# A change to a kernel

A Trainium2 kernel in raw Bass. Each change is traced through the code before it is run; then its result is given, and at the end why.

## The inputs

From the reference program:

~~~python
kernel_name = 'mk_vit_tower_d2_tok_img1024_r4_f31a0e'
~~~

The reference program's inputs, by name, type and shape:

~~~text
x: float32 [32, 64, 64, 3]
L0_tok_weight: float32 [256, 768]
L0_attn_Wq: float32 [1024, 256]
L0_attn_Wk: float32 [1024, 256]
L0_attn_Wv: float32 [1024, 256]
L0_attn_Wo: float32 [256, 1024]
L0_ffn_gate: float32 [256, 8]
L0_ffn_experts_w1: float32 [8, 256, 1024]
L0_ffn_experts_w2: float32 [8, 1024, 256]
L0_ffn_experts_w3: float32 [8, 256, 1024]
L1_attn_wq: float32 [256, 256]
L1_attn_wk: float32 [256, 256]
L1_attn_wv: float32 [256, 256]
L1_attn_wo: float32 [256, 256]
L1_attn_rf: float32 [64, 16]
L1_ffn_Wg: float32 [256, 8]
L1_ffn_alpha: float32 [8]
L1_ffn_ln_w: float32 [8, 256]
L1_ffn_ln_b: float32 [8, 256]
L1_ffn_fc1_w: float32 [8, 256, 1024]
L1_ffn_fc1_b: float32 [8, 1024]
L1_ffn_fc2_w: float32 [8, 1024, 256]
L1_ffn_fc2_b: float32 [8, 256]
~~~

## The kernel

This version passes the check below. Parts that the changes do not touch are left out, as marked.

~~~python
from contextlib import ExitStack
import concourse.bass as bass
import numpy as np
from concourse import mybir
F32 = mybir.dt.float32
I32 = mybir.dt.int32
U32 = mybir.dt.uint32
BF16 = mybir.dt.bfloat16
ALU = mybir.AluOpType
ACT = mybir.ActivationFunctionType
AX = mybir.AxisListType
P = 128
IMAGES, SIDE, CH, PATCH = 32, 64, 3, 16
SEQ = (SIDE // PATCH) ** 2
TOK = IMAGES * SEQ
NT = TOK // P
D = 256
KD = D // P
PD = CH * PATCH * PATCH
KP = PD // P
EMBED_SCALE = D**0.5 / PD**0.5
LN_EPS = 1e-5
# ... lines 23 to 25 left out
CLAMP = 50.0
H1, DH1, FEAT = 16, 16, 64
HC = P // DH1
HT = HC // 2
SLOT = [HT * (i // 2 % 2) + 2 * (i // 4) + i % 2 for i in range(HC)]
HEAD_IN = [SLOT.index(i) for i in range(HC)]
E = 8
FF = 1024
KF = FF // P
CAP = 160
CT = CAP - P
PART = P // KD
HF = KF // 2
LEAST = 96
OVER = -(-(TOK - CAP) // P)
ROWS = CAP + OVER * P
# ... lines 42 to 44 left out
VEC = 3 * KD + KF
W1X = W1 + VEC
SECOND = (2 * KD * FF, KD * FF)
C_ID, C_CAUSAL, C_IMAGE, C_BEFORE, C_ONE = 0, P, 2 * P, 3 * P, 4 * P
C_ROW0, C_IOTA, C_HEAD, C_ROUND = 5 * P, 5 * P + E, 5 * P + 2 * E, 5 * P + 3 * E
C_SLOT = C_ROUND + 1
C_ALL = C_SLOT + CAP
TWO_PI = 2.0 * np.pi
SIN_SCALE = 6.283178
ROUND = 1.5 * 2.0**23
RSQRT_MAGIC = 0x5F3759DF - 2**31
ROOT_SCALE = (256.0 / 3.0)**2
ONCE = (LN_EPS, ROOT_SCALE)
TWICE = ((1.0 + LN_EPS) * ROOT_SCALE, LN_EPS**2 * ROOT_SCALE)
# ... lines 59 to 73 left out
def build(nc, x_d, tokw_d, wq0_d, wk0_d, wv0_d, wo0_d, gate0_d, blob0_d, w1_d, rf_d, gate1_d,
          alpha_d, blob1_d, vec1_d, const_d, out_d, slots_d):
    with ExitStack() as ctx:
        def sb(name, shape, dt=F32):
            return ctx.enter_context(nc.sbuf_tensor(name, shape, dt))
        def sem(name):
            return ctx.enter_context(nc.semaphore(name))
        ps = ctx.enter_context(nc.psum_tensor("ps", [P, 8, 512], F32))
        const = sb("const", [P, C_ALL])
        ident = const[:, C_ID:C_ID + P]
# ... lines 84 to 102 left out
        area_y = sb("area_y", [P, 2 * NT * D])
        xnT = area_y[:, 0:KD * TOK].rearrange("p (t k n) -> p t k n", t=NT, k=KD)
        xin = area_y[:, KD * TOK:].rearrange("p (t d) -> p t d", t=NT)
        yg = area_y[:].rearrange("p (j t d) -> p j t d", j=2, t=NT)
        stats = sb("stats", [P, NT, 6])
# ... lines 108 to 138 left out
        gap = sb("gap", [P, NT])
        tg = sb("tg", [P, NT])
        g2 = sb("g2", [P, 2, NT])
        rowf = sb("rowf", [P, NT, E])
        prod = sb("prod", [P, 2, NT, E])
        slotf = sb("slotf", [P, 2, NT])
        slot = sb("slot", [P, 2, NT], I32)
        al2 = sb("al2", [P, 2, NT])
        mostf = sb("mostf", [P, 1])
        most = sb("most", [P, 2], I32)
        cols = sb("cols", [P, 2 * E], I32)
        hot = sb("hot", [P, 2, NT, CAP])
        back = sb("back", [P, TOK])
        back_more = sb("back_more", [P, TOK])
        last = sb("last", [P, 2, NT])
        g_last = sb("g_last", [P, NT])
        beyond = sb("beyond", [P, NT])
        xe = sb("xe", [P, 2, 2, D])
        xeT = sb("xeT", [P, 2, KD, CAP])
        act_g = sb("act_g", [P, 4, CAP])
        hid = sb("hid", [P, KF, CAP])
        x_parts = xeT[:].rearrange("p s k n -> p (s k n)").bitcast(BF16).rearrange(
            "p (s h k n) -> p s h k n", s=2, h=2, k=KD)
        h_parts = hid[:].rearrange("p f n -> p (f n)").bitcast(BF16).rearrange("p (f h n) -> p f h n", f=KF, h=2)
        w_high = wslot[:].rearrange("p s n -> p (s n)").bitcast(BF16).rearrange("p (s n t) -> p s n t", s=2, t=2)[
            :, :, :, 1]
        zero = hid[:].rearrange("p a b -> p (a b)")[:, 0:E * ROWS * D // P // 8]
        yT = sb("yT", [P, KD, CAP])
        ye = sb("ye", [P, 2, 2, D])
        area_q = sb("area_q", [P, NT * KD * 2 * P + NT * H1 * (DH1 + 1) + 2 * 4 * P])
        o = NT * KD * 2 * P
        qkT1 = area_q[:, 0:o].rearrange("p (t c j n) -> p t c j n", t=NT, c=KD, j=2)
        vs1 = area_q[:, o:o + NT * H1 * (DH1 + 1)].rearrange("p (t h d) -> p t h d", t=NT, h=H1)
        am = area_q[:, o + NT * H1 * (DH1 + 1):].rearrange("p (b a n) -> p b a n", b=2, a=4)
        qks = sb("qks", [P, NT, 2, H1])
        w_low1 = (area_q[:, 0:SECOND[0]].bitcast(BF16).rearrange("p (s n) -> p s n", s=2),
                  area_w[:, W0:W0 + SECOND[1]].bitcast(BF16).rearrange("p (s n) -> p s n", s=2))
        w_low2 = area_w[:, 0:KF * D].bitcast(BF16).rearrange("p (s n) -> p s n", s=2)
        dn = sb("dn", [P, 4, H1])
        on1 = sb("on1", [P, D])
        x_ld = [sem(f"x_ld{t}") for t in range(NT)]
        tokw2_ld = sem("tokw2_ld")
# ... lines 181 to 188 left out
            def __init__(self, eng, done):
                self.eng, self.done, self.n, self.guesses = eng, done, 0, 0
            def step(self, ins):
                ins.then_inc(self.done, 1)
                self.n += 1
                self.eng.wait_ge(self.done, self.n)
        guess_ready, rstd_ready = sem("guess_ready"), sem("rstd_ready")
        outer_guess = sem("outer_guess")
        def norm_stats(dve, st, t, src, ready, twice=False):
            st.step(nc.vector.bn_stats(stats[:, t, :], src[:, t, :]))
            st.step(nc.vector.bn_aggr(mv[:, t, :], stats[:, t, :]))
            if twice:
                st.step(nc.vector.tensor_scalar(var[:, t:t + 1], mv[:, t, 1:2], *TWICE, ALU.mult, ALU.add))
            else:
                st.step(nc.vector.tensor_scalar(var[:, t:t + 1], mv[:, t, 1:2], *ONCE, ALU.add, ALU.mult))
            nc.vector.tensor_scalar(rstd[:, t:t + 1].bitcast(I32), var[:, t:t + 1].bitcast(I32), -0.5,
                                    float(RSQRT_MAGIC), ALU.mult, ALU.add).then_inc(ready, 1)
        def norm_apply(eng, t, src, dst, done):
            eng.tensor_scalar(dst[:, t, :], src[:, t, :], mv[:, t, 0:1], rstd[:, t:t + 1],
                              ALU.subtract, ALU.mult).then_inc(done, 1)
        def refine(eng, work, step, t, done):
            y, v, w = rstd[:, t:t + 1], var[:, t:t + 1], work
            step(eng.tensor_scalar(w, y, v, y, ALU.mult, ALU.mult))
            step(eng.tensor_scalar(y, w, -3.0, y, ALU.add, ALU.mult))
            step(eng.tensor_scalar(w, y, v, y, ALU.mult, ALU.mult))
            step(eng.tensor_scalar(w, w, -40.0 / 3.0, w, ALU.add, ALU.mult))
            done(eng.tensor_scalar(y, w, 80.0, y, ALU.add, ALU.mult))
        def norm_tile(dve, st, t, src, dst, done):
            norm_stats(dve, st, t, src, guess_ready)
            st.guesses += 1
            dve.wait_ge(guess_ready, st.guesses)
            refine(nc.vector, newton[:, 0, :], st.step, t, st.step)
            norm_apply(nc.vector, t, src, dst, done)
        def outer_roots(st):
            v, y, w = outer_var[:], outer_rstd[:], outer_work[:]
            st.step(nc.vector.tensor_scalar(v, mv[:, :, 1], *ONCE, ALU.add, ALU.mult))
            st.step(nc.vector.tensor_scalar(y.bitcast(I32), v.bitcast(I32), -0.5, float(RSQRT_MAGIC), ALU.mult, ALU.add))
            st.step(nc.vector.tensor_tensor(w, y, y, ALU.mult))
            st.step(nc.vector.tensor_tensor(w, w, v, ALU.mult))
            st.step(nc.vector.scalar_tensor_tensor(y, w, -3.0, y, ALU.add, ALU.mult))
            st.step(nc.vector.tensor_tensor(w, y, y, ALU.mult))
            st.step(nc.vector.tensor_tensor(w, w, v, ALU.mult))
            st.step(nc.vector.scalar_tensor_tensor(w, w, -40.0 / 3.0, w, ALU.add, ALU.mult))
            st.step(nc.vector.scalar_tensor_tensor(y, w, 80.0, y, ALU.add, ALU.mult))
# ... lines 233 to 242 left out
        T_BANK = 0
        def transpose_pe(pe, n, t, to=ps[:, T_BANK, 0:D]):
            if n in ROUTE_NORM:
                src = h
                pe.wait_ge(wo_taken[ROUTE_NORM.index(n)], t + 1)
            else:
                src = xn
                pe.wait_ge(ln_done[n], t + 1)
            if t:
                pe.wait_ge(T_taken[n], t)
            for k in range(KD):
                mm = nc.tensor.transpose(to[:, k * P:(k + 1) * P], src[:, t, k * P:(k + 1) * P], ident)
            mm.then_inc(T_full[n], 1)
        def transpose_act(act, n, t, source=ps[:, T_BANK, 0:D]):
            act.wait_ge(T_full[n], t + 1)
            nc.scalar.copy(xnT[:, t, :, :].rearrange("p k n -> p (k n)"), source).then_inc(T_taken[n], 1)
        logit_full, sel_ready, place_full, slot_ready, cnt_ready = (
            [sem(f"{n}{m}") for m in range(2)] for n in
            ("logit_full", "sel_ready", "place_full", "slot_ready", "cnt_ready"))
        gap_ready, tanh_ready, gate_sum, centered = (
            sem(n) for n in ("gap_ready", "tanh_ready", "gate_sum", "centered"))
        scattered = sem("scattered")
        hot_ready, back_full = sem("hot_ready"), sem("back_full")
        gathered = [sem(f"gathered{t}") for t in range(NT)]
        before, ones = before_ones[:, 0, :], before_ones[:, 1, :]
        ROUTE_BANK = ((0, 0, 3, 5), (7, 7, 7, 0))
        def route(layer, t, what):
            o = D + (what * NT + t) * E
            return ps[:, ROUTE_BANK[layer][t], o:o + E]
        LOGIT, PLACE = ([[route(layer, t, what) for t in range(NT)] for layer in range(2)] for what in range(2))
        COUNT = [ps[:, ROUTE_BANK[layer][NT - 1], D + 2 * NT * E:D + (2 * NT + 1) * E]
                 for layer in range(2)]
        ROUTE_NORM = (1, 3)
        def logits_pe(pe, layer, t):
            pe.wait_ge(T_taken[ROUTE_NORM[layer]], t + 1)
            for k in range(KD):
                mm = nc.tensor.matmul(LOGIT[layer][t], xnT[:, t, k, :], gates[:, layer, k, :],
                                      start=(k == 0), stop=(k == KD - 1))
            mm.then_inc(logit_full[layer], 1)
        def center_pe(pe):
            pe.wait_ge(small_ld, 96)
            for k in range(KD):
                mm = nc.tensor.matmul(ps[:, 7, 0:2 * E], const[:, C_ONE:C_ONE + P], gates[:, :, k, :],
                                      start=(k == 0), stop=(k == KD - 1))
            mm.then_inc(gate_sum, 1)
        def center_dve(dve):
            dve.wait_ge(gate_sum, 1)
            for k in range(KD):
                nc.vector.scalar_tensor_tensor(gates[:, :, k, :], ps[:, 7, 0:2 * E].rearrange("p (m e) -> p m e", m=2),
                                               -1.0 / D, gates[:, :, k, :], ALU.mult, ALU.add).then_inc(centered, 1)
        def places_pe(pe, layer, t):
            pe.wait_ge(sel_ready[layer], t + 1)
            for u in range(t):
                nc.tensor.matmul(PLACE[layer][t], ones, sel[:, u, :], start=(u == 0), stop=False)
            mm = nc.tensor.matmul(PLACE[layer][t], before, sel[:, t, :], start=(t == 0), stop=True)
            if t == NT - 1:
                for u in range(NT):
                    mm = nc.tensor.matmul(COUNT[layer], ones, sel[:, u, :], start=(u == 0), stop=(u == NT - 1))
            mm.then_inc(place_full[layer], 1)
        def choose_dve(dve, st, layer, t):
            dve.wait_ge(logit_full[layer], t + 1)
            st.step(nc.vector.tensor_copy(lg[:, t, :], LOGIT[layer][t]))
            st.step(nc.vector.max(m8[:, t, :], lg[:, t, :]))
            st.step(nc.vector.max_index(i8[:, t, :], m8[:, t, :], lg[:, t, :]))
            st.step(nc.vector.tensor_copy(i2f[:, t, :], i8[:, t, 0:2]))
            st.step(nc.vector.tensor_tensor(oh[:, :, t, :], const[:, C_IOTA:C_IOTA + E].unsqueeze(1).to_broadcast([P, 2, E]),
                                            i2f[:, t, :].unsqueeze(2).to_broadcast([P, 2, E]), ALU.is_equal))
            nc.vector.tensor_tensor(sel[:, t, :], oh[:, 0, t, :], oh[:, 1, t, :], ALU.add).then_inc(sel_ready[layer], 1)
        def hots_dve(dve, layer, t):
            dve.wait_ge(place_full[layer], t + 1)
            dve.wait_ge(sel_ready[layer], t + 1)
            def one_hot(i, e):
                nc.vector.scalar_tensor_tensor(hot[:, i, t, :], const[:, C_SLOT:], PLACE[layer][t][:, e:e + 1],
                                               sel[:, t, e:e + 1].to_broadcast([P, CAP]), ALU.is_equal,
                                               ALU.mult).then_inc(hot_ready, 1)
            one_hot(0, 0)
            nc.vector.tensor_tensor(rowf[:, t, :], PLACE[layer][t], const[:, C_ROW0:C_ROW0 + E], ALU.add)
            one_hot(1, E - 1)
        def slots_dve(dve, st, layer, t):
            dve.wait_ge(hot_ready, 2 * (layer * NT + t) + 2)
            st.step(nc.vector.tensor_tensor(prod[:, :, t, :], oh[:, :, t, :],
                                            rowf[:, t, :].unsqueeze(1).to_broadcast([P, 2, E]), ALU.mult))
            st.step(nc.vector.tensor_reduce(slotf[:, :, t], prod[:, :, t, :], AX.X, ALU.add))
            nc.vector.tensor_copy(slot[:, :, t], slotf[:, :, t]).then_inc(slot_ready[layer], 1)
        def counts_dve(st, layer):
            st.step(nc.vector.tensor_reduce(mostf[:], COUNT[layer], AX.X, ALU.max))
            nc.vector.tensor_copy(most[:, layer:layer + 1], mostf[:]).then_inc(cnt_ready[layer], 1)
        def cols_dve(layer):
            nc.vector.tensor_scalar(cols[:, layer * E:(layer + 1) * E], COUNT[layer], float(LEAST), float(CAP),
                                    ALU.max, ALU.min).then_inc(cnt_ready[layer], 1)
        def gaps_dve(st, root):
            st.step(nc.vector.tensor_tensor(gap[:], m8[:, :, 0], m8[:, :, 1], ALU.subtract))
            nc.vector.tensor_tensor(gap[:], gap[:], root[:], ALU.mult).then_inc(gap_ready, 1)
        def gates_dve(dve, st, layer):
            dve.wait_ge(tanh_ready, layer + 1)
            nc.vector.tensor_scalar(g2[:, 0, :], tg[:], 0.5, 0.5, ALU.mult, ALU.add).then_inc(dve_step, 1)
            st.n += 1
            st.step(nc.vector.tensor_scalar(g2[:, 1, :], tg[:], -0.5, 0.5, ALU.mult, ALU.add))
            if layer == 1:
                al = alpha[:].unsqueeze(1).to_broadcast([P, NT, E])
                for k in range(2):
                    st.step(nc.vector.tensor_tensor(prod[:, k, :, :], oh[:, k, :, :], al, ALU.mult))
                st.step(nc.vector.tensor_reduce(al2[:], prod[:], AX.X, ALU.add))
                st.step(nc.vector.tensor_tensor(g2[:], g2[:], al2[:], ALU.mult))
            st.step(nc.vector.tensor_scalar(beyond[:], rowf[:, :, E - 1], float((E - 1) * ROWS + CAP), None, ALU.is_ge))
            st.step(nc.vector.tensor_tensor(last[:], g2[:], oh[:, :, :, E - 1], ALU.mult))
            st.step(nc.vector.tensor_tensor(g_last[:], last[:, 0, :], last[:, 1, :], ALU.add))
            st.step(nc.vector.tensor_tensor(g2[:], g2[:], last[:], ALU.subtract))
            st.step(nc.vector.tensor_tensor(last[:], last[:], beyond[:].unsqueeze(1).to_broadcast([P, 2, NT]), ALU.mult))
            st.step(nc.vector.tensor_tensor(g2[:], g2[:], last[:], ALU.add))
        def gates_act(act, layer):
            act.wait_ge(gap_ready, layer + 1)
            nc.scalar.activation(tg[:], gap[:], ACT.Tanh, scale=0.5).then_inc(tanh_ready, 1)
# ... lines 356 to 415 left out
        FILL = {s: n for n, s in enumerate(fills)}
# ... lines 417 to 576 left out
        def scatter(pool, layer, t, src):
            pool.wait_ge(slot_ready[layer], t + 1)
            pool.wait_ge((ln_done[1], xin_ready)[layer], t + 1)
            if layer == 0 and t == 0:
                pool.wait_ge(zeroed, 8 * 16)
            for k in range(2):
                nc.gpsimd.indirect_dma_start(slots_d, bass.IndirectOffsetOnAxis(ap=slot[:, k, t:t + 1], axis=0),
                                             src[:, t, :], None).then_inc(scattered, 16)
        def gather(pool, layer, t):
            for k in range(2):
                nc.gpsimd.indirect_dma_start(yg[:, k, t, :], None, slots_d,
                                             bass.IndirectOffsetOnAxis(ap=slot[:, k, t:t + 1], axis=0)
                                             ).then_inc(gathered[t], 16)
        def gathered_dve(dve, st, layer, t, done=None):
            dve.wait_ge(gathered[t], 32 * (layer + 1))
            for k in range(2):
                ins = nc.vector.scalar_tensor_tensor(h[:, t, :], yg[:, k, t, :], g2[:, k, t:t + 1], h[:, t, :],
                                                     ALU.mult, ALU.add)
                if k == 1 and done is not None:
                    ins.then_inc(done, 1)
                else:
                    st.step(ins)
        LAST_BANK = (3, 5, 1, 2)
        def last_back_dve(dve, st, layer, t):
            dve.wait_ge(back_full, layer * NT + t + 1)
            st.step(nc.vector.scalar_tensor_tensor(h[:, t, :], ps[:, LAST_BANK[t], 0:D], g_last[:, t:t + 1], h[:, t, :],
                                                   ALU.mult, ALU.add))
        slots_v = slots_d.rearrange("(e r) d -> e r d", r=ROWS)
        slots_t = slots_v[:, CAP:ROWS, :].rearrange("e (j r) d -> e j r d", r=P)
        class Pass:
            def __init__(self, name, layer, rows, slots, more):
                self.layer, self.rows = layer, rows
                self.x_load = x_ld[2 * layer:2 * layer + 2] if more else [sem(f"{name}_x_load{s}") for s in range(slots)]
                self.stored = [sem(f"{name}_stored{s}") for s in range(slots)]
                self.xT_full, self.xT_ready = sem(f"{name}_xT_full"), sem(f"{name}_xT_ready")
                self.gu_full, self.g_ready = sem(f"{name}_gu_full"), sem(f"{name}_g_ready")
                if more or layer == 0:
                    self.hid_ready = sem(f"{name}_hid_ready")
                self.y_full, self.yT_ready = sem(f"{name}_y_full"), sem(f"{name}_yT_ready")
                self.z_full, self.z_taken = sem(f"{name}_z_full"), sem(f"{name}_z_taken")
                if more:
                    self.x_high, self.high_ready = sem(f"{name}_x_high"), sem(f"{name}_high_ready")
# ... lines 619 to 621 left out
        def loaded(L, e):
            return 16 * (L * E // 2 + e // 2 + 1)
        def half_of(weights, L, half):
            return weights[:, 0:SECOND[L]].rearrange("p (c f) -> p c f", f=FF)[:, :, half * HF * P:(half + 1) * HF * P]
        over_w = [sem(f"over_w{m}") for m in range(2)]
        main = [Pass(f"main{m}", m, CAP, 2, True) for m in range(2)]
        over = [Pass(f"over{m}", m, P, 1, False) for m in range(2)]
        def rows_in_pe(pe, m, s):
            R = m.rows
            if R > P:
                rest = ps[:, 0, P:P + KD * R].rearrange("p (k n) -> p k n", n=R)[:, :, 0:PART]
                nc.tensor.transpose(rest, xe[:, s, 1, 0:P], ident)
            for k in range(KD):
                mm = nc.tensor.transpose(ps[:, 0, k * R:k * R + P], xe[:, s, 0, k * P:(k + 1) * P], ident)
            mm.then_inc(m.xT_full, 1)
        FIRST_BANK = 1
        def first_rows_pe(pe, layer, t):
            pe.wait_ge(hot_ready, 2 * (layer * NT + t) + 1)
            pe.wait_ge((ln_done[1], xin_ready)[layer], t + 1)
            src = (xn, xin)[layer]
            for k in range(KD):
                mm = nc.tensor.matmul(ps[:, FIRST_BANK + k, 0:CAP], src[:, t, k * P:(k + 1) * P], hot[:, 0, t, :],
                                      start=(t == 0), stop=(t == NT - 1))
            if t == NT - 1:
                mm.then_inc(main[layer].xT_full, 1)
        BACK_BANK = ((6, 7), (6, 5))
        def back_rows_pe(pe, layer, t):
            pe.wait_ge(hot_ready, 2 * (layer * NT + t) + 2)
            main_bank, more_bank = BACK_BANK[layer]
            nc.tensor.transpose(ps[:, main_bank, t * P:(t + 1) * P], hot[:, 1, t, 0:P], ident)
            mm = nc.tensor.transpose(ps[0:CT, more_bank, t * P:(t + 1) * P], hot[:, 1, t, P:CAP], ident)
            if t == NT - 1:
                mm.then_inc(T_full[ROUTE_NORM[layer]], 1)
        def back_rows_act(act, layer):
            main_bank, more_bank = BACK_BANK[layer]
            act.wait_ge(T_full[ROUTE_NORM[layer]], NT + 1)
            nc.scalar.copy(back[:], ps[:, main_bank, :])
            nc.scalar.copy(back_more[0:CT, :], ps[0:CT, more_bank, :]).then_inc(T_taken[ROUTE_NORM[layer]], 1)
        def last_back_pe(pe, m):
            pe.wait_ge(m.z_taken, E + 1)
            for t in range(NT):
                nc.tensor.matmul(ps[:, LAST_BANK[t], 0:D], back[:, t * P:(t + 1) * P], ye[:, 1, 0, :], start=True, stop=False)
                nc.tensor.matmul(ps[:, LAST_BANK[t], 0:D], back_more[0:CT, t * P:(t + 1) * P], ye[0:CT, 1, 1, :],
                                 start=False, stop=True).then_inc(back_full, 1)
        def layers_pe(pe, m, n, s, w):
            R, L = m.rows, m.layer
            hidden = m.g_ready if L == 1 else m.hid_ready
            pe.wait_ge(m.xT_ready, n + 1)
            for f in range(KF):
                pe.wait_ge(hidden, KF * n + f + 1)
                for j in range(2 if L == 0 else 1):
                    for k in range(KD):
                        o = j * KD * FF + k * FF + f * P
                        mm = nc.tensor.matmul(ps[:, 1 + f % 4, j * R:(j + 1) * R], w[:, o:o + P], xeT[:, s, k, 0:R],
                                              start=(k == 0), stop=(k == KD - 1))
                mm.then_inc(m.gu_full, 1)
            base = (2 if L == 0 else 1) * KD * FF
            for d in range(KD):
                for f in range(KF):
                    if d == 0:
                        pe.wait_ge(hidden, KF * n + f + 1 + 4)
                    o = base + f * D + d * P
                    mm = nc.tensor.matmul(ps[:, (5, 7)[d], 0:R], w[:, o:o + P], hid[:, f, 0:R],
                                          start=(f == 0), stop=(f == KF - 1))
                mm.then_inc(m.y_full, 1)
        def rows_out_pe(pe, m, n):
            R = m.rows
            for d in range(KD):
                pe.wait_ge(m.yT_ready, KD * n + d + 1)
                if d == 0:
                    pe.wait_ge(m.z_taken, n + 1)
                mm = nc.tensor.transpose(ps[:, 6, d * P:(d + 1) * P], yT[:, d, 0:P], ident)
                if R > P:
                    mm = nc.tensor.transpose(ps[0:CT, 6, D + d * P:D + (d + 1) * P], yT[:, d, P:R], ident)
            mm.then_inc(m.z_full, 1)
        def expert_act(act, m, n, w):
            R, L = m.rows, m.layer
            for f in range(KF):
                act.wait_ge(m.gu_full, KF * n + f + 1)
                if L == 0:
                    nc.scalar.activation(act_g[:, f % 4, 0:R], ps[:, 1 + f % 4, 0:R], ACT.Silu).then_inc(m.g_ready, 1)
                else:
                    nc.scalar.activation(hid[:, f, 0:R], ps[:, 1 + f % 4, 0:R], ACT.Gelu_apprx_tanh,
                                         bias=w[:, V_B1 + f:V_B1 + f + 1]).then_inc(m.g_ready, 1)
            results_act(act, m, n, w)
        def results_act(act, m, n, w):
            R, L = m.rows, m.layer
            for d in range(KD):
                act.wait_ge(m.y_full, KD * n + d + 1)
                if L == 0:
                    ins = nc.scalar.copy(yT[:, d, 0:R], ps[:, (5, 7)[d], 0:R])
                else:
                    ins = nc.scalar.activation(yT[:, d, 0:R], ps[:, (5, 7)[d], 0:R], ACT.Identity,
                                               bias=w[:, V_B2 + d:V_B2 + d + 1])
                ins.then_inc(m.yT_ready, 1)
        def rows_in_dve(dve, m, n, s, w):
            R, L = m.rows, m.layer
            dve.wait_ge(m.xT_full, n + 1)
            for k in range(KD):
                src = ps[:, 0, k * R:(k + 1) * R]
                if L == 0:
                    ins = nc.vector.tensor_copy(xeT[:, s, k, 0:R], src)
                else:
                    ins = nc.vector.tensor_scalar(xeT[:, s, k, 0:R], src, w[:, V_LNW + k:V_LNW + k + 1],
                                                  w[:, V_LNB + k:V_LNB + k + 1], ALU.mult, ALU.add)
            ins.then_inc(m.xT_ready, 1)
        def hidden_dve(dve, m, n):
            R = m.rows
            for f in range(KF):
                dve.wait_ge(m.g_ready, KF * n + f + 1)
                nc.vector.tensor_tensor(hid[:, f, 0:R], act_g[:, f % 4, 0:R], ps[:, 1 + f % 4, R:2 * R],
                                        ALU.mult).then_inc(m.hid_ready, 1)
        def rows_out_dve(dve, m, n, s, out_free):
            R = m.rows
            dve.wait_ge(m.z_full, n + 1)
            dve.wait_ge(m.stored[s], out_free)
            ins = nc.vector.tensor_copy(ye[:, s, 0, :], ps[:, 6, 0:D])
            if R > P:
                ins = nc.vector.tensor_copy(ye[0:CT, s, 1, :], ps[0:CT, 6, D:2 * D])
            ins.then_inc(m.z_taken, 1)
        width = [nc.tensor.shape_register(s) for s in range(2)]
        def cols_pe(pe, L, e, s):
            filled_slots = pe.value_load(cols[0:1, bass.ds(L * E + e, 1)], min_val=LEAST, max_val=CAP)
            pe.move_shape([width[s]], [[(1, filled_slots)]])
        def product_parts(out, s, high_at, low, low_at, x_high, x_low, first, last, narrow):
            if narrow:
                out, x_high, x_low = (a.shape_from_register(width[s]) for a in (out, x_high, x_low))
            nc.tensor.matmul(out, w_high[:, s, high_at:high_at + P], x_high, start=first, stop=False)
            nc.tensor.matmul(out, w_high[:, s, high_at:high_at + P], x_low, start=False, stop=False)
            return nc.tensor.matmul(out, low[:, s, low_at:low_at + P], x_high, start=False, stop=last)
        BEHIND = 2
        def split_first_pe(pe, m, n, s, before=True, narrow=True, then=True):
            R, L = m.rows, m.layer
            pe.wait_ge(m.xT_ready, n + 1)
            for f in range(KF):
                if f % HF == 0:
                    pe.wait_ge(m.low1_ready, 2 * n + f // HF + 1)
                if f == HF and then:
                    cols_pe(pe, L, n + 1, 1 - s)
                if f == BEHIND and before:
                    rows_out_pe(pe, m, n - 1)
                pe.wait_ge(m.hid_ready, KF * n + f + 1)
                for j in range(2 if L == 0 else 1):
                    for k in range(KD):
                        o = (j * KD + k) * FF + f * P
                        mm = product_parts(ps[:, 1 + f % 4, j * R:(j + 1) * R], s, o, w_low1[L], o,
                                           x_parts[:, s, 0, k, :], x_parts[:, s, 1, k, :], k == 0, k == KD - 1,
                                           narrow)
                mm.then_inc(m.gu_full, 1)
        def split_second_pe(pe, m, n, s, narrow=True):
            R, L = m.rows, m.layer
            pe.wait_ge(m.low2_ready, n + 1)
            for d in range(KD):
                for f in range(KF):
                    if d == 0:
                        pe.wait_ge(m.hid_ready, KF * n + f + 1 + 4)
                    o = f * D + d * P
                    mm = product_parts(ps[:, (5, 7)[d], 0:R], s, SECOND[L] + o, w_low2, o,
                                       h_parts[:, f, 0, :], h_parts[:, f, 1, :], f == 0, f == KF - 1, narrow)
                mm.then_inc(m.y_full, 1)
        def split_expert_act(act, m, n, w):
            R, L = m.rows, m.layer
            def high(f):
                act.wait_ge((m.prod_ready, m.g_ready)[L], KF * n + f + 1 + 4)
                nc.scalar.copy(h_parts[:, f, 0, :], (ps[:, 1 + f % 4, R:2 * R], ps[:, 1 + f % 4, 0:R])[L]
                               ).then_inc(m.high_ready, 1)
            for f in range(KF):
# ... lines 789 to 800 left out
        def split_rows_in_dve(dve, m, n, s, w, both=next_rows):
            dve.wait_ge(m.xT_full, n + 1)
            if m.layer == 1:
# ... lines 804 to 808 left out
                dve.wait_ge(m.x_f32, n + 1)
            high, low = x_parts[:, s, 0, :, :], x_parts[:, s, 1, :, :]
            nc.vector.tensor_copy(high, both).then_inc(m.x_high, 1)
            dve.wait_ge(m.x_high, n + 1)
            nc.vector.tensor_tensor(low, both, high, ALU.subtract).then_inc(m.xT_ready, 1)
        def split_hidden_dve(dve, m, n, between=None):
            L, R = m.layer, m.rows
            def hidden_at(f):
                return ps[:, 1 + f % 4, R:2 * R] if L == 0 else ps[:, 1 + f % 4, 0:R]
            def low(f):
                dve.wait_ge(m.high_ready, KF * n + f + 1)
                nc.vector.tensor_tensor(h_parts[:, f, 1, :], hidden_at(f), h_parts[:, f, 0, :],
                                        ALU.subtract).then_inc(m.hid_ready, 1)
            for f in range(KF):
                if L == 0:
                    dve.wait_ge(m.g_ready, KF * n + f + 1)
                    nc.vector.tensor_tensor(hidden_at(f), act_g[:, f % 4, :], ps[:, 1 + f % 4, R:2 * R],
                                            ALU.mult).then_inc(m.prod_ready, 1)
                if f:
                    low(f - 1)
                if f == BEHIND and between is not None:
                    between()
            low(KF - 1)
        def overflow(eng, L):
            eng.wait_ge(cnt_ready[L], 1)
            return eng.value_load(most[0:1, L:L + 1], min_val=0, max_val=TOK) > CAP
        def moe_pe(pe, L):
            m, o = main[L], over[L]
            def turn_rows(s, count):
                pe.wait_ge(m.x_load[s], 16 + LOADS * count)
                rows_in_pe(pe, m, s)
            more = overflow(pe, L)
            pe.wait_ge(cnt_ready[L], 2)
            split_first_pe(pe, m, 0, 0, before=False, narrow=False)
            turn_rows(1, 1)
            pe.wait_ge(T_taken[ROUTE_NORM[L]], NT + 1)
            split_second_pe(pe, m, 0, 0, narrow=False)
            with pe.Fori(0, E // 2 - 1) as it:
                split_first_pe(pe, m, 2 * it + 1, 1)
                turn_rows(0, it + 1)
                split_second_pe(pe, m, 2 * it + 1, 1)
                split_first_pe(pe, m, 2 * it + 2, 0)
                turn_rows(1, it + 2)
                split_second_pe(pe, m, 2 * it + 2, 0)
            rows_out_pe(pe, m, E - 2)
            split_first_pe(pe, m, E - 1, 1, before=False, then=False)
            split_second_pe(pe, m, E - 1, 1)
            rows_out_pe(pe, m, E - 1)
            with pe.If(more):
                with pe.Fori(0, E) as e:
                    with pe.Fori(0, OVER) as j:
                        pe.wait_ge(o.x_load[0], 16 * (OVER * e + j) + 16)
                        rows_in_pe(pe, o, 0)
                        pe.wait_ge(over_w[L], 16 * e + 16)
                        layers_pe(pe, o, OVER * e + j, 0, wover)
                        rows_out_pe(pe, o, OVER * e + j)
                pe.wait_ge(o.z_taken, E * OVER + 1)
            last_back_pe(pe, m)
        def moe_act(act, L):
            m, o = main[L], over[L]
            back_rows_act(act, L)
            if L == 1:
                act.sem_inc(m.g_ready, 4)
            for n in range(E):
                split_expert_act(act, m, n, vec[:, n, :])
                if n == E - 1:
                    gates_act(act, L)
                results_act(act, m, n, vec[:, n, :])
            with act.If(overflow(act, L)):
                if L == 1:
                    act.sem_inc(o.g_ready, 4)
                with act.Fori(0, E) as e:
                    with act.Fori(0, OVER) as j:
                        expert_act(act, o, OVER * e + j, wover[:, W1:W1X])
        def moe_dve(dve, st, L):
            m, o = main[L], over[L]
            dve.sem_inc(m.z_taken, 1)
            dve.sem_inc(m.hid_ready, 4)
            if L == 0:
                dve.sem_inc(m.prod_ready, 4)
            def rows_of(n, rows=next_rows):
                split_rows_in_dve(dve, m, n, n % 2, vec[:, n, :], rows)
            def rows_out(n):
                rows_out_dve(dve, m, n, n % 2, 32 * (n // 2) + 32)
            cols_dve(L)
# ... lines 894 to 897 left out
                gaps_dve(st, outer_rstd)
            rows_of(1)
            for n in range(1, E - 2):
                split_hidden_dve(dve, m, n)
                rows_of(n + 1)
                rows_out(n - 1)
            split_hidden_dve(dve, m, E - 2, lambda: rows_out(E - 3))
            rows_of(E - 1)
            rows_out(E - 2)
            split_hidden_dve(dve, m, E - 1)
            gates_dve(dve, st, L)
            more = overflow(dve, L)
            rows_out(E - 1)
            with dve.If(more):
                dve.sem_inc(o.z_taken, 1)
                if L == 0:
                    dve.sem_inc(o.hid_ready, 4)
                with dve.Fori(0, E) as e:
                    with dve.Fori(0, OVER) as j:
                        if L == 1:
                            dve.wait_ge(over_w[L], 16 * e + 16)
                        rows_in_dve(dve, o, OVER * e + j, 0, wover[:, W1:W1X])
                        if L == 0:
                            hidden_dve(dve, o, OVER * e + j)
                        rows_out_dve(dve, o, OVER * e + j, 0, 16 * (OVER * e + j) + 16)
        def rows_of(e, first, count):
            return slots_v[bass.ds(e, 1), first:first + count, :].rearrange("o r d -> (o r) d")
        LOADS = 16 * (1 + KD)
        def load_rows(eng, m, e, s):
            eng.dma_start(xe[:, s, 0, :], rows_of(e, 0, P)).then_inc(m.x_load[s], 16)
            for k in range(KD):
                eng.dma_start(xe[k * PART:k * PART + CT, s, 1, 0:P], rows_of(e, P, CT)[:, k * P:(k + 1) * P]
                              ).then_inc(m.x_load[s], 16)
        def low_first(pool, L, e, s):
            for half, ready in enumerate((wa_load[s], wb_load[s])):
                pool.wait_ge(ready, loaded(L, e))
                nc.gpsimd.tensor_tensor(half_of(w_low1[L][:, s, :], L, half), half_of(wslot[:, s, :], L, half),
                                        half_of(w_high[:, s, :], L, half), ALU.subtract).then_inc(main[L].low1_ready, 1)
        def low_second(pool, L, e, s):
            pool.wait_ge(w2_load[s], loaded(L, e))
            o = SECOND[L]
            nc.gpsimd.tensor_tensor(w_low2[:, s, :], wslot[:, s, o:o + KF * D], w_high[:, s, o:o + KF * D],
                                    ALU.subtract).then_inc(main[L].low2_ready, 1)
        def moe_pool(pool, L):
            m, o = main[L], over[L]
# ... lines 943 to 945 left out
            with pool.If(overflow(pool, L)):
                with pool.Fori(0, E) as e:
                    with pool.Fori(0, OVER) as j:
                        n = OVER * e + j
                        pool.wait_ge(o.z_taken, n + 1)
                        pool.dma_start(xe[:, 0, 0, :], slots_t[bass.ds(e, 1), bass.ds(j, 1), :, :].rearrange(
                            "a b r d -> (a b r) d")).then_inc(o.x_load[0], 16)
                pool.wait_ge(o.stored[0], 16 * E * OVER + 16)
            for s in range(2):
                pool.wait_ge(m.stored[s], 32 * (E // 2 - s) + 32)
        def load_first(sp, L, blob, e, s, half):
            sp.dma_start(half_of(wslot[:, s, :], L, half), half_of(one_expert(blob, e), L, half)
                         ).then_inc((wa_load, wb_load)[half][s], 16)
        def load_second(sp, L, blob, e, s):
            width = (W0, W1)[L]
            sp.dma_start(wslot[:, s, SECOND[L]:width], one_expert(blob, e)[:, SECOND[L]:width]).then_inc(w2_load[s], 16)
        def moe_sp(sp, L, blob, width, next_blob=None):
            m, o = main[L], over[L]
            for s in range(2):
                sp.sem_inc(m.stored[s], 32)
            def store_rows(e, s):
                sp.wait_ge(m.z_taken, e + 1 + 1)
                sp.dma_start(rows_of(e, 0, P), ye[:, s, 0, :]).then_inc(m.stored[s], 16)
                sp.dma_start(rows_of(e, P, CT), ye[0:CT, s, 1, :]).then_inc(m.stored[s], 16)
            sp.wait_ge(scattered, 16 * 2 * NT * (L + 1))
            load_rows(sp, m, 1, 1)
# ... lines 972 to 981 left out
            with sp.If(overflow(sp, L)):
                sp.sem_inc(o.stored[0], 16)
                with sp.Fori(0, E) as e:
                    sp.wait_ge(o.z_taken, OVER * e + 1)
                    sp.dma_start(wover[:, 0:width], one_expert(blob, e)).then_inc(over_w[L], 16)
                    with sp.Fori(0, OVER) as j:
                        sp.wait_ge(o.z_taken, OVER * e + j + 1 + 1)
                        sp.dma_start(slots_t[bass.ds(e, 1), bass.ds(j, 1), :, :].rearrange("a b r d -> (a b r) d"),
                                     ye[:, 0, 0, :]).then_inc(o.stored[0], 16)
            if next_blob is not None:
                sp.wait_ge(gathered[NT - 1], 32)
# ... lines 993 to 997 left out
        def one_expert(blob, e):
            return blob[bass.ds(e, 1), :, :].rearrange("o p n -> (o p) n")
# ... lines 1000 to 1005 left out
            def norms(t):
                pe.wait_ge(sq_ready, t + 1)
                for c in range(KD):
                    for j in range(2):
                        o = (t * 2 + j) * H1 + c * HC
                        mm = nc.tensor.matmul(ps[:, 3, o:o + HC], qksq[:, t % 2, c, j, :],
                                              const[:, C_HEAD:C_HEAD + HC], start=True, stop=True)
                mm.then_inc(norm_full, 1)
# ... lines 1014 to 1035 left out
        def project1_act(act):
            act.wait_ge(ln_done[2], 1)
            nc.scalar.activation(early[:, 0:1], const[:, C_ONE:C_ONE + 1], ACT.Exp)
            for t in range(NT):
# ... lines 1040 to 1043 left out
                nc.scalar.activation(qksq[:, t % 2].rearrange("p c j n -> p (c j n)"), ps[:, 4 + t % 2, :], ACT.Square)
                nc.scalar.copy(qkT1[:, t].rearrange("p c j n -> p (c j n)"), ps[:, 4 + t % 2, :]).then_inc(sq_ready, 1)
                act.wait_ge(v_full, t + 1)
                nc.scalar.copy(v1[:, t, :], ps[:, 6 + t % 2, 0:D]).then_inc(v_ready, 1)
            act.wait_ge(norm_full, NT)
            nc.scalar.activation(qks[:].rearrange("p t j h -> p (t j h)"), ps[:, 3, 0:NT * 2 * H1], ACT.Exp,
                                 scale=-0.5).then_inc(qks_ready, 1)
        def norm2_dve(dve, st):
            for t in range(NT):
                gathered_dve(dve, st, 0, t)
                last_back_dve(dve, st, 0, t)
                norm_tile(dve, st, t, h, xn, ln_done[2])
        def values1_dve(dve, st):
            dve.wait_ge(v_ready, NT)
            dve.wait_ge(qks_ready, 1)
            st.step(nc.vector.tensor_scalar(qks[:], qks[:], FEAT**-0.5, None, ALU.mult))
            for t in range(NT):
                ks = qks[:, t, 1, :]
                nc.vector.tensor_tensor(vs1[:, t, :, 0:DH1], v1[:, t, :].rearrange("p (h d) -> p h d", h=H1),
                                        ks.unsqueeze(2).to_broadcast([P, H1, DH1]), ALU.mult)
                ins = nc.vector.tensor_copy(vs1[:, t, :, DH1], ks)
            ins.then_inc(vs_ready, 1)
        F_BANK = (1, 2, 6, 4)
        A_BANK = 3
        HALF = P // 2
        RT_BANK = [ps[:, b, 0:D] for b in ROUTE_BANK[1]]
# ... lines 1070 to 1188 left out
        def attn1_act(act):
            nc.scalar.activation(early[:, 1:2], const[:, C_BEFORE:C_BEFORE + 1], ACT.Sin)
            for step, n in order1():
# ... lines 1192 to 1204 left out
                elif step == "onT":
                    act.wait_ge(oT_full, n + 1)
                    nc.scalar.copy(oT[:, 0:KD, :].rearrange("p k n -> p (k n)"), ps[:, 0, 0:D]).then_inc(oT_ready, 1)
                elif step == "rT":
                    transpose_act(act, 3, n, RT_BANK[n])
        def attn1_dve(dve, st):
            image = const[:, C_IMAGE:C_IMAGE + P].unsqueeze(1).to_broadcast([P, 4, P])
            for step, n in order1():
                if step == "values":
                    values1_dve(dve, st)
                elif step == "angles":
                    dve.wait_ge(whole_ready, n + 1)
                    nc.vector.scalar_tensor_tensor(vt[:, n % 3, :], vt[:, n % 3, :], ROUND, ps[:, F_BANK[n % 4], :],
                                                   ALU.subtract, ALU.subtract).then_inc(F_taken, 1)
                elif step == "kernel":
                    dve.wait_ge(A_full, n + 1)
# ... lines 1221 to 1311 left out
            def norm(t):
                pool.wait_ge(outer_guess, t + 3)
                if t < NT - 1:
                    refine(nc.gpsimd, newton[:, 1, :], own.step, t, own.step)
                    norm_apply(nc.gpsimd, t, h, xin, xin_ready)
                else:
                    refine(nc.gpsimd, newton[:, 1, :], own.step, t, lambda ins: ins.then_inc(rstd_ready, 1))
# ... lines 1319 to 1347 left out
        def _(act):
            for t in range(NT):
                act.wait_ge(emb_mm, t + 1)
                nc.scalar.mul(h[:, t, :], ps[:, 1 + t, 0:D], EMBED_SCALE).then_inc(emb_h, 1)
            attn0_act(act)
            moe_act(act, 0)
            project1_act(act)
            attn1_act(act)
            moe_act(act, 1)
# ... lines 1357 to 1382 left out
def kernel(x, L0_tok_weight, L0_attn_Wq, L0_attn_Wk, L0_attn_Wv, L0_attn_Wo, L0_ffn_gate, L0_ffn_experts_w1,
# ... lines 1384 to 1387 left out
    from concourse.bass_utils import run_bass_kernel_spmd
    def rows(a, n):
        return np.asarray(a).reshape(n, P, -1).transpose(1, 0, 2)
    def expert_rows(a):
        a = np.asarray(a)
        return a.reshape(E, -1, P, a.shape[-1]).transpose(0, 2, 1, 3).reshape(E, P, -1)
    def in_slots(a):
        return a.reshape(D, KD, HC, DH1)[:, :, HEAD_IN, :].reshape(D, D)
# ... lines 1396 to 1426 left out
    ins = [nc.dram_tensor(n, a.shape, mybir.dt.from_np(a.dtype), kind="ExternalInput").ap() for n, a in arrays.items()]
    out = nc.dram_tensor("out_dram", (TOK, D), F32, kind="ExternalOutput").ap()
    slots = nc.dram_tensor("slots_dram", (E * ROWS, D), F32, kind="Internal").ap()
# ... lines 1430 to 1433 left out
~~~

## The check

Each version is built for the chip and then run in the instruction-level simulator with its race detector on. The run must end, and the outputs must be finite and agree with the reference within bounds. A version can fail by a data race, a semaphore race, a deadlock, NaN or inf, wrong values, a read of memory that it has not written, or a refusal by the build. The simulator fills memory that was never written with NaN and refuses most reads of bytes that still belong to an earlier tile.

## Change 1, to the kernel above

~~~diff
--- before.py
+++ after.py
@@ -148,8 +148,8 @@
         most = sb("most", [P, 2], I32)
         cols = sb("cols", [P, 2 * E], I32)
         hot = sb("hot", [P, 2, NT, CAP])
-        back = sb("back", [P, TOK])
-        back_more = sb("back_more", [P, TOK])
+        back = sb("back", [P, TOK], BF16)
+        back_more = sb("back_more", [P, TOK], BF16)
         last = sb("last", [P, 2, NT])
         g_last = sb("g_last", [P, NT])
         beyond = sb("beyond", [P, NT])
@@ -165,6 +165,8 @@
         zero = hid[:].rearrange("p a b -> p (a b)")[:, 0:E * ROWS * D // P // 8]
         yT = sb("yT", [P, KD, CAP])
         ye = sb("ye", [P, 2, 2, D])
+        last_high, last_low = ([ye[:, 1, n, :].bitcast(BF16).rearrange("p (i d) -> p i d", i=2)[:, i] for n in range(2)]
+                               for i in range(2))
         area_q = sb("area_q", [P, NT * KD * 2 * P + NT * H1 * (DH1 + 1) + 2 * 4 * P])
         o = NT * KD * 2 * P
         qkT1 = area_q[:, 0:o].rearrange("p (t c j n) -> p t c j n", t=NT, c=KD, j=2)
@@ -263,6 +265,7 @@
             sem(n) for n in ("gap_ready", "tanh_ready", "gate_sum", "centered"))
         scattered = sem("scattered")
         hot_ready, back_full = sem("hot_ready"), sem("back_full")
+        last_high_ready, last_low_ready = sem("last_high_ready"), sem("last_low_ready")
         gathered = [sem(f"gathered{t}") for t in range(NT)]
         before, ones = before_ones[:, 0, :], before_ones[:, 1, :]
         ROUTE_BANK = ((0, 0, 3, 5), (7, 7, 7, 0))
@@ -658,11 +661,16 @@
             nc.scalar.copy(back[:], ps[:, main_bank, :])
             nc.scalar.copy(back_more[0:CT, :], ps[0:CT, more_bank, :]).then_inc(T_taken[ROUTE_NORM[layer]], 1)
         def last_back_pe(pe, m):
-            pe.wait_ge(m.z_taken, E + 1)
+            pe.wait_ge(last_low_ready, 2 * m.layer + 1)
             for t in range(NT):
-                nc.tensor.matmul(ps[:, LAST_BANK[t], 0:D], back[:, t * P:(t + 1) * P], ye[:, 1, 0, :], start=True, stop=False)
-                nc.tensor.matmul(ps[:, LAST_BANK[t], 0:D], back_more[0:CT, t * P:(t + 1) * P], ye[0:CT, 1, 1, :],
-                                 start=False, stop=True).then_inc(back_full, 1)
+                to, hots = ps[:, LAST_BANK[t], 0:D], back[:, t * P:(t + 1) * P]
+                nc.tensor.matmul(to, hots, last_high[0], start=True, stop=False)
+                nc.tensor.matmul(to, hots, last_low[0], start=False, stop=False)
+            pe.wait_ge(last_low_ready, 2 * m.layer + 2)
+            for t in range(NT):
+                to, hots = ps[:, LAST_BANK[t], 0:D], back_more[0:CT, t * P:(t + 1) * P]
+                nc.tensor.matmul(to, hots, last_high[1][0:CT], start=False, stop=False)
+                nc.tensor.matmul(to, hots, last_low[1][0:CT], start=False, stop=True).then_inc(back_full, 1)
         def layers_pe(pe, m, n, s, w):
             R, L = m.rows, m.layer
             hidden = m.g_ready if L == 1 else m.hid_ready
@@ -731,6 +739,16 @@
                 dve.wait_ge(m.g_ready, KF * n + f + 1)
                 nc.vector.tensor_tensor(hid[:, f, 0:R], act_g[:, f % 4, 0:R], ps[:, 1 + f % 4, R:2 * R],
                                         ALU.mult).then_inc(m.hid_ready, 1)
+        LAST_ROWS = ((P, ps[:, 6, 0:D]), (CT, ps[0:CT, 6, D:2 * D]))
+        def last_rows_act(act, m):
+            act.wait_ge(m.z_full, E)
+            act.wait_ge(m.stored[1], 32 * (E // 2))
+            for (count, rows), high in zip(LAST_ROWS, last_high):
+                nc.scalar.copy(high[0:count], rows).then_inc(last_high_ready, 1)
+        def last_rows_dve(dve, m):
+            for n, ((count, rows), high, low) in enumerate(zip(LAST_ROWS, last_high, last_low)):
+                dve.wait_ge(last_high_ready, 2 * m.layer + n + 1)
+                nc.vector.tensor_tensor(low[0:count], rows, high[0:count], ALU.subtract).then_inc(last_low_ready, 1)
         def rows_out_dve(dve, m, n, s, out_free):
             R = m.rows
             dve.wait_ge(m.z_full, n + 1)
@@ -874,6 +892,7 @@
                 if n == E - 1:
                     gates_act(act, L)
                 results_act(act, m, n, vec[:, n, :])
+            last_rows_act(act, m)
             with act.If(overflow(act, L)):
                 if L == 1:
                     act.sem_inc(o.g_ready, 4)
@@ -907,7 +926,7 @@
             split_hidden_dve(dve, m, E - 1)
             gates_dve(dve, st, L)
             more = overflow(dve, L)
-            rows_out(E - 1)
+            last_rows_dve(dve, m)
             with dve.If(more):
                 dve.sem_inc(o.z_taken, 1)
                 if L == 0:
~~~

### Trace

1. Hunks in order.
 - `back`, `back_more` become BF16.
 - `last_high`, `last_low` are new BF16 views of `ye[:, 1, n, :]`, n = 0, 1.
 - Two semaphores are added: `last_high_ready`, `last_low_ready`.
 - `last_back_pe` waits on `last_low_ready` instead of `m.z_taken`, and issues four matmuls per tile in two loops over banks 3, 5, 1, 2.
 - `LAST_ROWS`, `last_rows_act`, `last_rows_dve` are added: both functions read bank 6 and write `ye` slot 1.
 - `moe_act` calls `last_rows_act` after the expert loop.
 - `moe_dve` replaces `rows_out(E - 1)` with `last_rows_dve`.

2. Views. `ye[:, 1, n, :]` holds 256 fp32, so 512 bf16 per partition, split as `(i d)` with i = 2 and d = 256. The outer generator is unpacked at once: i = 0 gives the two highs, i = 1 the two lows. High n covers bytes 0..511 of block n and low n covers bytes 512..1023. They do not overlap. `high[0:count]` is [128, 256] for n = 0 and [32, 256] for n = 1, matching `rows`. SBUF use shrinks.

3. Operand legality. `nc.scalar.copy(high, rows)` reads fp32 PSUM and writes bf16 SBUF, which ScalarE may do. The subtract takes one PSUM input and one SBUF input, so the limit of one PSUM tensor input on VectorE holds. The matmuls pair bf16 with bf16 into fp32 PSUM. The second set contracts over partitions 0..31 for both operands. All are legal.

4. Values. `hot` is an `is_equal` times `sel`; both are 0 or 1, so bf16 `back` is exact. A value is carried as bf16 high plus bf16 remainder, about 16 significant bits, and each output row picks one slot. This matches the split used in `product_parts` closely enough. No value fault appears.

5. Removed increment. `rows_out(E - 1)` raised `m.z_taken` from 8 to 9. Does a remaining wait need 9? `store_rows(e, s)` waits for `e + 2`, so a call with e = 7 would. The calls are partly left out in `moe_sp`. The final Pool waits are 32*(4-0)+32 = 160 for slot 0, which is 32 + 4 stores, and 32*3+32 = 128 for slot 1, which is 32 + 3 stores. These totals fit stores of experts 0..6 only. `rows_out_pe` for n = 7 waits for `z_taken` 8, that is the initial 1 plus rows_out 0..6. No visible wait requires 9.

6. Slot 1 reuse. `last_rows_act` waits for `m.stored[1]` at 32*4 = 128. The old call waited for 32*(7//2)+32 = 128. Stores of experts 1, 3, 5 have completed, so overwriting `ye` slot 1 is ordered. DVE writes the lows only after ACT's increment, so the order carries through.

7. Progress. ACT waits for `z_full` 8, raised by `rows_out_pe(pe, m, E - 1)`, which needs both `yT_ready` increments from ACT's earlier `results_act` and `z_taken` 8 from DVE's earlier `rows_out(E - 2)`. DVE's `gates_dve` needs Tanh, issued on ACT before `results_act` of n = 7. No cycle exists.

8. Counts. Layer 0 takes `last_high_ready` to 1, 2 and layer 1 to 3, 4; DVE waits for 2L+1 and 2L+2. `last_low_ready` runs the same way, and PE waits for 2L+1, then 2L+2. Each semaphore has one incrementing engine whose queue is strict FIFO. Closed.

9. Accumulation. For t = 0..3 the groups start in banks 3, 5, 1, 2, one per bank, and stay open across the second wait. No other `start=True` enters those banks in between, so the bits survive. Each `back_full` increment sits on the last of the four matmuls for its bank, so `last_back_dve` for t = 0 reads bank 3 while PE is on another bank.

10. Earlier readers of these banks. ACT's read of bank 5 in `results_act` precedes `yT_ready`, then `z_full`, then the new chain. DVE's reads of banks 1..4 precede its subtract on the strict FIFO queue. PE then waits for `last_low_ready`. Closed.

11. Bank 6, the two engines in time. ACT issues
 `nc.scalar.copy(high[0:count], rows).then_inc(last_high_ready, 1)` twice: copy A0 reads `ps[:, 6, 0:D]` on all partitions; copy A1 reads `ps[0:CT, 6, D:2 * D]` on partitions 0..31. DVE waits for `last_high_ready` 1 (layer 0), then V0 subtracts, reading `ps[:, 6, 0:D]`. It then waits for 2, and V1 reads `ps[0:CT, 6, D:2 * D]`.
 Which line orders A1 against V0? A1 has no wait after A0; ACT's waits both stand before the loop. V0 waits only for A0. Both become ready when A0 ends, and A1 streams 256 elements beside V0's 256.

12. Does it matter that both are reads in different columns? The Trainium skill's PSUM page treats a bank × 32-partition quadrant as the unit: ScalarE-read with VectorE-read there raises `PSUM_COLLISION`, disjoint columns included, and readers may get wrong data. Here bank 6, quadrant 0 is read by A1 and by V0. The old code had only DVE read bank 6 at this point, through two `tensor_copy` instructions on one queue. V1 is ordered after A1 by the second wait, so the exposed pair is A1 with V0, in each layer.

13. Can other work separate them? If DVE is late, still inside `gates_dve`, A1 could finish first; that is schedule luck, since no semaphore enforces it. Elsewhere the printed expert code hands a bank from one engine to the other by a wait: `low(f)` waits for `high_ready` on its own bank, and ACT's next `high` is in another bank. The new pair departs from that pattern.

14. Overflow branch. `dve.sem_inc(o.z_taken, 1)` follows V1's issue. The next PE write of bank 6 also needs overflow rows handled by DVE behind V1 on its FIFO queue, then ACT's `yT_ready`. ACT's `last_rows_act` precedes its branch. Closed.

15. Weighing. Counts, views, precision, slot reuse and accumulation all hold. The one unclosed place is bank 6: A1 on ACT and V0 on DVE touch the same bank and quadrant with nothing ordering them, first met at the end of layer 0's experts. Whether the check reports a pair of reads as a bank conflict is the remaining doubt; if it does not, nothing else found would stop the version. The forecast is a PSUM bank conflict, held with moderate confidence.

Verdict before the run: it fails with a data race (chance of passing: 49 in 100).

### Result

The version failed with a data race.

~~~text
PsumBankConflict: PSUM bank conflict (core 0): DVE READ(ps) and the earlier Activation READ(ps) both use PSUM bank 6, partitions 0-31, and nothing orders them: the earlier instruction is Activation instruction #225 and engine DVE is only synchronized with Activation instructions through #224.
Prior Instruction I-4158 : ACT TensorCopy out=[dt.bfloat16@ye_set+1536:[[2048, 32], [1, 256]]] in=[dt.float32@ps_set+3328:[[4096, 32], [1, 256]]]  update:S[last_high_ready]++1
Current Instruction I-5622 : DVE TensorTensor wait:S[last_high_ready]>=1 out=[dt.bfloat16@ye_set+1280:[[2048, 128], [1, 256]]] in=[dt.float32@ps_set+3072:[[4096, 128], [1, 256]], dt.bfloat16@ye_set+1024:[[2048, 128], [1, 256]]] op=AluOpType.subtract  update:S[last_low_ready]++1
~~~

## Trying a fix

Steps 11 and 12 found it: the message's Activation read #225 is copy A1 (+3328), and the DVE read is V0 (+3072), waiting only for A0, #224. Both use bank 6, partitions 0-31. Let V0 wait for the second `last_high_ready` increment; one wait before the loop supplies that.

~~~diff
--- before.py
+++ after.py
@@ -747,6 +747,6 @@
                 nc.scalar.copy(high[0:count], rows).then_inc(last_high_ready, 1)
         def last_rows_dve(dve, m):
-            for n, ((count, rows), high, low) in enumerate(zip(LAST_ROWS, last_high, last_low)):
-                dve.wait_ge(last_high_ready, 2 * m.layer + n + 1)
+            dve.wait_ge(last_high_ready, 2 * m.layer + 2)
+            for (count, rows), high, low in zip(LAST_ROWS, last_high, last_low):
                 nc.vector.tensor_tensor(low[0:count], rows, high[0:count], ALU.subtract).then_inc(last_low_ready, 1)
         def rows_out_dve(dve, m, n, s, out_free):
~~~

Both ACT copies now finish before either subtract reads bank 6, in both layers. The counts stay 2 and 4, and ACT never waits for these subtracts before its copies, so no cycle appears. The split of the last rows and both PE waits stay. The remaining risk is a fault the first one hid, likely in left-out lines: a wait that needed the removed `z_taken` increment, or the numerical bounds. Chance of passing: 90 in 100.

The patched version passed the check.

The run confirms that one wait for both copies orders bank 6 in both layers and that no hidden fault stops the check; it was not run on a chip. The patch cures the fault. It gives up the overlap of A1 with V0, and since PE's first set of matmuls waits for V0, that set now follows A1 as well. A wait of ACT on V0's `last_low_ready` increment before A1 is another place, not run.

## Why change 1 failed

The deciding rule is the one the Trainium skill's PSUM page gives: ScalarE and VectorE accesses to one bank and 32-partition quadrant have to be ordered, even two reads of disjoint columns. Before the change `rows_out(E - 1)` drained bank 6 on DVE alone.

A chip could be harmed whenever the two reads overlap in time: overlapping ScalarE and VectorE reads there are measured to raise `PSUM_COLLISION` and mostly return wrong data.

The trace in hindsight. The forecast was right, and steps 11 and 12 decided it. The doubt in step 15, whether the check reports a pair of reads, is settled: it does. Step 13's point that late DVE work is only schedule luck agrees with the message's "nothing orders them". Steps 5 and 6 rest partly on store calls left out of `moe_sp`; the patched version passed with the `z_taken` increment still removed and the `m.stored[1]` wait unchanged. That run showed no second fault.

To carry over. When a drain of one PSUM bank is split between ScalarE and VectorE in a chain of pieces, check each piece of one engine against every piece of the other by bank and 32-partition quadrant, counting reads against reads and ignoring columns; each pair that shares both needs an order, in either direction.
